# A change to a kernel

A Trainium2 kernel in Tile for eight cores. Each change is traced through the code before it is run; then its result is given, and at the end why.

## The inputs

From the reference program:

~~~python
kernel_name = 'mk_sandwich_d1_jaxref_r4_d56d23'
~~~

The reference program's inputs, by name, type and shape, before any split over the cores:

~~~text
L0_attn_x: bfloat16 [4, 1024, 512]
L0_attn_Wq: bfloat16 [512, 512]
L0_attn_Wk: bfloat16 [512, 128]
L0_attn_Wv: bfloat16 [512, 128]
L0_attn_Wo: bfloat16 [512, 512]
L0_ffn_gate_w: bfloat16 [64, 512]
L0_ffn_gate_up_proj: bfloat16 [64, 512, 384]
L0_ffn_down_proj: bfloat16 [64, 192, 512]
L0_ffn_shared_gate_w: bfloat16 [384, 512]
L0_ffn_shared_up_w: bfloat16 [384, 512]
L0_ffn_shared_down_w: bfloat16 [512, 384]
~~~

## The kernel

This version passes the check below. Parts that the changes do not touch are left out, as marked.

~~~python
import numpy as np
import concourse.bass as bass
import concourse.tile as tile
from concourse import mybir
from concourse.kernels.custom_comms.mesh import tile_mesh_allgather_device, tile_mesh_alltoall_device
G = [list(range(8))]
W8 = ("core_a", "core_b", "hbm")
BF = mybir.dt.bfloat16
F32 = mybir.dt.float32
I32 = mybir.dt.int32
U32 = mybir.dt.uint32
ALU = mybir.AluOpType
ACTF = mybir.ActivationFunctionType
AX = mybir.AxisListType
NB, S, D, E, CAP, I_, SI = 4, 1024, 512, 64, 128, 192, 384
T = NB * S
# ... lines 17 to 27 left out
def _tables():
# ... lines 29 to 31 left out
    fr = np.outer(np.arange(S, dtype=np.float32), inv)
    c, s = np.cos(fr), np.sin(fr)
    rope = np.zeros((128, S), np.float32)
    for h in range(4):
        for d in range(16):
            rope[32 * h + d] = c[:, d // 2]
            rope[32 * h + 16 + d] = (-1.0 if d % 2 == 0 else 1.0) * s[:, d // 2]
# ... lines 39 to 63 left out
    return rope.astype(bf), big, small
def kernel(tc: tile.TileContext, ins: dict, outs: list) -> None:
# ... lines 66 to 83 left out
    ):
        xs = cp.tile([128, NB, D], BF, name="xs")
# ... lines 86 to 92 left out
        for b in range(1, NB):
            nc.sync.dma_start(out=xs[:, b, :], in_=xv[:, b, :])
        ident, tri, rep = big[:, 0:128], big[:, 128:256], big[0:32, 256:384]
        hsel = big[:, 384:388]
        neg = big[:, 388:516]
        selb = big[:, 516:516 + 1024].rearrange("p (b s) -> p b s", b=8)
        diag = big[:, 1540:1540 + 64]
        iota16 = big[:, 1604:1620]
        lt8 = big[:, 1620:1684].rearrange("p (e f) -> p e f", e=8)
        iota1 = big[:, 1684:1812]
        wks = cp.tile([128, 4, 16], BF, name="wks")
        nc.scalar.dma_start(out=wks[:], in_=wk[:, :].rearrange("(k p) c -> p k c", p=128))
        wb = cp.tile([128, 4, 48], BF, name="wb")
        nc.scalar.dma_start(out=wb[:, :, 32:48], in_=wv[:, :].rearrange("(k p) c -> p k c", p=128))
        rope = cp.tile([128, S], BF, name="rope")
        nc.scalar.dma_start(out=rope[:], in_=rope_d[:, :])
        ropk = cp.tile([48, S], BF, name="ropk")
        nc.scalar.dma_start(out=ropk[0:32, :], in_=rope_d[0:32, :])
        mhalf = cp.tile([128, 4], F32, name="mhalf")
        nc.gpsimd.memset(mhalf[:], -0.5)
        nc.vector.memset(ropk[32:48, :], 1.0)
        wa = cp.tile([128, 4, 4, 32], BF, name="wa")
        wqv = wqs[:].rearrange("p k (h d) -> p (k h) d", h=4)
        wav = wa[:].rearrange("p k h d -> p (k h) d")
        nc.gpsimd.tensor_copy(wav[:, :, 0:16], wqv)
        nc.gpsimd.tensor_copy(wav[:, :, 16:32:2], wqv[:, :, 1:16:2])
        nc.gpsimd.tensor_copy(wav[:, :, 17:32:2], wqv[:, :, 0:16:2])
        nc.gpsimd.tensor_copy(wb[:, :, 0:16], wks[:])
        nc.gpsimd.tensor_copy(wb[:, :, 16:32:2], wks[:, :, 1:16:2])
        nc.gpsimd.tensor_copy(wb[:, :, 17:32:2], wks[:, :, 0:16:2])
        xtab = dp.tile([T + 128, D], BF, name="xtab")
# ... lines 124 to 147 stand in the diff
                nc.tensor.transpose(ps[:, k, :], src[:, 128 * k:128 * k + 128], ident)
            o = wp.tile([128, 4, 128], BF, name=name, bufs=bufs)
            nc.vector.tensor_copy(o[:], ps[:])
            return o
        state = [dict() for _ in range(NB)]
        mv0 = cp.tile([128, NB, 2], F32, name="mv0")
        r0 = cp.tile([128, NB], F32, name="r0")
        ve0 = cp.tile([128, NB], F32, name="ve0")
        xTs = []
        for grp in ((0,), (1, 2, 3)):
            lo, hi = grp[0], grp[-1] + 1
            for b in grp:
                st6 = wp.tile([128, 6], F32, name="st6")
                nc.vector.bn_stats(st6[:], xs[:, b, :])
                nc.vector.bn_aggr(mv0[:, b, :], st6[:])
            nc.vector.tensor_scalar(ve0[:, lo:hi], mv0[:, lo:hi, 1], EPS, None, ALU.add)
            nc.gpsimd.tensor_tensor(r0[:, lo:hi], ve0[:, lo:hi], mhalf[:, lo:hi], ALU.pow)
            for b in grp:
                xn = wp.tile([128, D], BF, name="xn")
                nc.vector.tensor_scalar(xn[:], xs[:, b, :], mv0[:, b, 0:1], r0[:, b:b + 1], ALU.subtract, ALU.mult)
                xTs.append(transpose4(xn, "xT", bufs=4))
        for b in range(NB):
            xall = wp.tile([128, 8, 512], BF, name="xall", tag="b8", bufs=4)
            tile_mesh_allgather_device(tc, xall[:], xTs[b][:].rearrange("p k t -> p (k t)"),
                                       "R p f -> S p R f", replica_groups=G)
            state[b]["xall"] = xall
        xl = state[3]["xall"]
        small = cp.tile([128, 40], F32, name="small")
        wos = cp.tile([128, 4, D], BF, name="wos")
        gws = cp.tile([64, D], BF, name="gws")
        sgs = [pp.tile([128, D], BF, name=f"sg{c}", tag="xg", bufs=10) for c in range(3)]
        sus = [pp.tile([128, D], BF, name=f"su{c}", tag="xg", bufs=10) for c in range(3)]
        sds = [pp.tile([128, SI], BF, name=f"sd{c}", tag="xg", bufs=10) for c in range(4)]
        gus = cp.tile([128, 8, 4, SI], BF, name="gus")
        dns = cp.tile([96, 8, 2, D], BF, name="dns")
        zer = cp.tile([128, 1, D], BF, name="zer")
# ... lines 184 to 187 left out
        for b in range(NB):
# ... lines 189 to 191 left out
            vps.append(vp)
        sentinel = dp.tile([128, 2], BF, name="sentinel")
        hold = nc.sync.dma_start(out=sentinel[:, :], in_=xl[:, 7, 0:2])
        with tc.issue_after(hold.ins):
# ... lines 196 to 200 left out
            for c in range(3):
                nc.sync.dma_start(out=sgs[c][:], in_=sg[128 * c:128 * c + 128, :])
                nc.sync.dma_start(out=sus[c][:], in_=su[128 * c:128 * c + 128, :])
# ... lines 204 to 207 left out
                    nc.sync.dma_start(out=gus[:, e, k], in_=gup[e, 128 * k:128 * k + 128, :])
                for k in range(2):
                    nc.sync.dma_start(out=dns[:, e, k], in_=dwn[e, 96 * k:96 * k + 96, :])
            nc.sync.dma_start(out=xtab[T:T + 128, :], in_=zer[:, 0, :])
            for i in range(12):
                nc.sync.dma_start(out=ptab[256 * i:256 * (i + 1), :].rearrange("(k p) d -> p k d", p=128),
                                  in_=zer[:].to_broadcast([128, 2, D]))
            nc.sync.dma_start(out=ptab[T:T + 128, :], in_=zer[:, 0, :])
        sgT = cp.tile([128, 4, SI], BF, name="sgT")
        suT = cp.tile([128, 4, SI], BF, name="suT")
        sdT = cp.tile([128, 3, D], BF, name="sdT")
        gwT = cp.tile([128, 4, E], BF, name="gwT")
        def wT_gate():
            ps = misc([128, 4, 64], BF)
            for k in range(4):
                nc.tensor.transpose(ps[:, k, :], gws[:, 128 * k:128 * k + 128], ident[0:64, 0:64])
            nc.vector.tensor_copy(gwT[:], ps[:])
        def wT_up(src, dst, k):
            ps = misc([128, 3, 128], BF)
            for c in range(3):
                nc.tensor.transpose(ps[:, c, :], src[c][:, 128 * k:128 * k + 128], ident)
            nc.vector.tensor_copy(dst[:, k, :], ps[:].rearrange("p c t -> p (c t)"))
        def wT_down(k):
            ps = misc([128, 4, 128], BF)
            for c in range(4):
                nc.tensor.transpose(ps[:, c, :], sds[c][:, 128 * k:128 * k + 128], ident)
            nc.vector.tensor_copy(sdT[:, k, :], ps[:].rearrange("p c t -> p (c t)"))
        def qkv_units(b):
            st = state[b]
            st["qp"] = wp.tile([128, S], BF, name="qp")
# ... lines 238 to 259 stand in the diff
                nc.tensor.matmul(pk[:], rep, st["kb"][0:32, sl], start=True, stop=True)
                nc.vector.tensor_scalar(st["kp"][:, sl], pk[:], 1.0, 0.0, ALU.mult, ALU.max,
                                        accum_out=st["km"][:, n:n + 1])
            def vrow(n):
                pv = misc([128, 4, 16], F32)
                for j in range(4):
                    jj = 4 * n + j
                    nc.tensor.matmul(pv[:, j, :], st["kb"][32:48, 128 * jj:128 * jj + 128], ident[32:48, 32:48],
                                     start=True, stop=True)
                nc.vector.tensor_copy(vps[b][:, 4 * n:4 * n + 4, 0:16], pv[:])
            def bound():
                qp, kp, km = st["qp"], st["kp"], st["km"]
                ex = wp.tile([128, 5], F32, name="exb")
                nc.vector.tensor_scalar(qp[:], qp[:], 1.0, 0.0, ALU.mult, ALU.max, accum_out=ex[:, 0:1])
                nc.vector.tensor_scalar(qp[:], qp[:], 1.0, 0.0, ALU.mult, ALU.min, accum_out=ex[:, 1:2])
                nc.vector.tensor_scalar(kp[:], kp[:], 1.0, 0.0, ALU.mult, ALU.min, accum_out=ex[:, 2:3])
                nc.vector.scalar_tensor_tensor(ex[:, 3:4], ex[:, 1:2], -1.0, ex[:, 0:1], ALU.mult, ALU.max)
                nc.vector.tensor_tensor(km[:, 0:1], km[:, 0:1], km[:, 1:2], ALU.max)
                nc.vector.scalar_tensor_tensor(ex[:, 4:5], ex[:, 2:3], -1.0, km[:, 0:1], ALU.mult, ALU.max)
                bd = wp.tile([128, 1], BF, name="bd")
                nc.vector.tensor_tensor(bd[:], ex[:, 3:4], ex[:, 4:5], ALU.mult)
                st["bd"] = bd
            def flag():
                pf = misc([1, 4], F32)
                nc.tensor.matmul(pf[:], st["bd"][:], hsel, start=True, stop=True)
                fx = wp.tile([1, 1], F32, name="fx")
                nc.vector.tensor_reduce(fx[:], pf[:], AX.X, ALU.max)
# ... lines 287 to 295 stand in the diff
                js = [0, 1, 2, 3] if J == 0 else [4, 0, 5, 1, 6, 2, 7, 3]
                for n, j in enumerate(js):
                    steps.append((b, J, j, n == 0, n == len(js) - 1))
        accs = {}
        def s_exp(b, J, j, first, last):
            st = state[b]
            qp, kp = st["qp"], st["kp"]
            qo = 128 * max(0, j - 4 * J)
            pts = []
            for hp in range(2):
                sp = psS.tile([128, 2, 512], F32, name="sp", tag="sp")
                for hh in range(2):
                    h = 2 * hp + hh
                    hs = slice(32 * h, 32 * h + 32)
                    nc.tensor.matmul(sp[:, hh, qo:512], kp[hs, 128 * j:128 * j + 128],
                                     qp[hs, 512 * J + qo:512 * J + 512], start=True, stop=(j < 4 * J),
                                     skip_group_check=True)
                if j >= 4 * J:
                    for hh in range(2):
                        nc.tensor.matmul(sp[:, hh, qo:qo + 128], ident, neg, start=False, stop=True,
                                         skip_group_check=True)
                pt = pp.tile([128, 2, 512], BF, name="pt", bufs=5)
                nc.scalar.activation(pt[:, :, qo:512], sp[:, :, qo:512], ACTF.Exp, scale=0.25)
                pts.append(pt)
            return pts, qo
        def pv_step(b, J, j, first, last, pts, qo):
            if first:
                accs[(b, J)] = psA.tile([128, 512], F32, name="acc", tag="acc")
            acc = accs[(b, J)]
            for h in range(4):
# ... lines 326 to 331 left out
        def exact_attention(b):
            st = state[b]
            qp, kp, on = st["qp"], st["kp"], st["on"]
            fl = nc.values_load(st["fl"][0:1, 0:1], min_val=0, max_val=1)
            with tc.If(fl > 0):
                sc = wp.tile([128, 2, 1024], F32, name="sc", tag="b8", bufs=4)
                pb = wp.tile([128, 4, 1024], BF, name="pb", tag="b8", bufs=4)
                ssb, kcol = sc[:, 0], sc[:, 1]
                prob, pT, bias = pb[:, 0], pb[:, 1].rearrange("p (j q) -> p j q", j=8), pb[:, 2]
# ... lines 341 to 343 left out
                with tc.For_i(0, 8) as i:
                    nc.vector.tensor_scalar(bias, kcol, qi[:], -1.0e30, ALU.is_gt, ALU.mult)
                    for h in range(4):
                        qh = pb[:, 3, 128 * h:128 * h + 128]
                        nc.vector.tensor_scalar(qh, qp[:, bass.ds(i * 128, 128)], hsel[:, h:h + 1], None, ALU.mult)
# ... lines 349 to 351 left out
                        nc.vector.tensor_tensor(ssb, sp[:].rearrange("p n c -> p (n c)"), bias, ALU.add)
# ... lines 353 to 361 left out
                        for j in range(8):
                            nc.tensor.matmul(po[:], pT[:, j, :], vps[b][:, j, :], start=(j == 0), stop=(j == 7))
                        rx = wp.tile([128, 1], F32, name="rx", bufs=1)
                        nc.vector.reciprocal(rx[:], po[:, 16:17])
                        nc.vector.tensor_scalar(on[:, bass.ds(i, 1), h, :], po[:, 0:16].unsqueeze(1), rx[:], None, ALU.mult)
                    nc.vector.tensor_scalar(qi[:], qi[:], 128.0, None, ALU.add)
        def norm_out(b, J):
            st = state[b]
            if "on" not in st:
                st["on"] = wp.tile([128, 8, 4, 16], BF, name="on")
            on, asb = st["on"], st["asb"]
            ps = misc([128, 4, 4, 32], F32)
            for i in range(4):
                nc.tensor.matmul(ps[:, i].rearrange("p h d -> p (h d)"), asb[:, 128 * i:128 * i + 128], ident,
                                 start=True, stop=True)
            rc = wp.tile([128, 4, 4, 1], F32, name="rc")
            nc.vector.reciprocal(rc[:], ps[:, :, :, 16:17])
            nc.vector.tensor_tensor(on[:, 4 * J:4 * J + 4], ps[:, :, :, 0:16],
                                    rc[:].to_broadcast([128, 4, 4, 16]), ALU.mult)
            if J == 1:
                exact_attention(b)
                of = wp.tile([128, 8, 64], BF, name="of")
                tile_mesh_alltoall_device(tc, of[:], on[:].rearrange("p i h d -> p i (h d)"), replica_groups=G)
                st["of"] = of
        mws = cp.tile([128, NB, 8, 16], BF, name="mws")
        def post_units(b):
            st = state[b]
            def u1():
                st["oT"] = transpose4(st["of"][:].rearrange("p r f -> p (r f)"), "oT")
            def u2():
# ... lines 392 to 404 stand in the diff
            def u4():
                xn2 = wp.tile([128, D], BF, name="xn2")
                nc.vector.tensor_scalar(xn2[:], st["z"][:], st["mv2"][:, 0:1], st["r2"][:], ALU.subtract, ALU.mult)
                st["xn2"] = xn2
                if b == NB - 1:
                    st["xa"] = wp.tile([128, 8, D], BF, name="xa", tag="b8", bufs=4)
                    dst = st["xa"][:]
                else:
                    dst = xtab[S * b:S * b + S, :].rearrange("(r p) f -> p r f", p=128)
                tile_mesh_allgather_device(tc, dst, xn2[:], "R p f -> S p R f", replica_groups=G,
                                           stream="last" if b == NB - 1 else None)
            def u4b():
                st["x2T"] = transpose4(st["xn2"], "xT", bufs=4)
            def u5():
                pg = misc([128, E], F32)
                for k in range(4):
                    nc.tensor.matmul(pg[:], st["x2T"][:, k, :], gwT[:, k, :], start=(k == 0), stop=(k == 3))
                lg = wp.tile([128, E + 2], F32, name="lg")
                nc.vector.memset(lg[:, E:E + 2], -3.0e38)
                nc.vector.tensor_copy(lg[:, 0:E], pg[:])
                m8 = wp.tile([128, 8], F32, name="m8")
                nc.vector.max(m8[:], lg[:, 0:E])
                nm = wp.tile([128, 1], F32, name="nm")
                nc.vector.tensor_scalar(nm[:], m8[:, 0:1], -1.0, None, ALU.mult)
                nc.vector.memset(m8[:, 6:8], -3.0e38)
                lr = wp.tile([128, E + 2], F32, name="lr")
                nc.vector.match_replace(lr[:], m8[:], lg[:], 3.0e38)
                mw = wp.tile([128, 8, 16], BF, name="mw")
                lrv = lr[:, 0:E].rearrange("p (r e) -> p r e", r=8)
                nc.vector.tensor_scalar(mw[:, :, 0:8], lrv, 1.0e38, None, ALU.is_ge)
# ... lines 435 to 438 left out
            def u6():
# ... lines 440 to 445 left out
            return [(0, .22, .33, u1), (1.2, .85, .75, u2), (1.5, 0, 1.35, u3), (1.5, 0, .46, u4), (1.2, .22, .33, u4b), (1.2, .15, .75, u5), (1.5, 0, .3, u6)]
        def shared_units(b):
            st = state[b]
            def s1():
                st["pgt"] = misc([128, 3, 128], F32)
                for c in range(3):
                    for k in range(4):
                        nc.tensor.matmul(st["pgt"][:, c, :], sgT[:, k, 128 * c:128 * c + 128], st["x2T"][:, k, :],
# ... lines 454 to 457 left out
            def s2():
                put = misc([128, 3, 128], F32)
                for c in range(3):
                    for k in range(4):
                        nc.tensor.matmul(put[:, c, :], suT[:, k, 128 * c:128 * c + 128], st["x2T"][:, k, :],
                                         start=(k == 0), stop=(k == 3))
                tg = wp.tile([128, 3, 128], F32, name="tg", bufs=1)
                nc.vector.scalar_tensor_tensor(tg[:], st["th"][:], 1.0, st["pgt"][:], ALU.add, ALU.mult)
# ... lines 466 to 470 left out
        def route_units(b, tail):
# ... lines 472 to 474 left out
            def r1():
                C = misc([128, 8, 8], F32)
# ... lines 477 to 486 left out
                nc.vector.tensor_scalar(pos[:], pos[:], 1, None, ALU.subtract)
# ... lines 488 to 494 left out
                if b + 1 < NB:
                    with nc.allow_low_precision("counts up to 32 are exact in bf16"):
                        ms = wp.tile([128, 8], BF, name="ms")
                        nc.vector.tensor_reduce(ms[:], M[:, :, 0:8].rearrange("p t e -> p e t"), AX.X, ALU.add)
                        if b:
                            nc.vector.tensor_tensor(ms[:], ms[:], msum[0][:], ALU.add)
# ... lines 501 to 507 left out
            def r2():
# ... lines 509 to 520 left out
            return [(4.5, .3, .8, r1), (1, 0, 1.1, r2a), (.5, 0, .8, r2)]
        def slots(b0, nb):
            Gp = misc([128, 3, 64], F32)
            n = 0
            for b in range(b0, b0 + nb):
                HIt = state[b]["HI"][:].rearrange("p (t e) a -> p t (e a)", t=8)
                LV = state[b]["LV"]
                for t in range(8):
                    nc.tensor.matmul(Gp[:], HIt[:, t, :], LV[:, t].rearrange("p v e b -> p v (e b)"),
                                     start=(n == 0), stop=(n == 8 * nb - 1))
                    n += 1
            gm = wp.tile([128, 3, 64], BF, name="gm")
            nc.vector.tensor_tensor(gm[:], Gp[:], diag.unsqueeze(1).to_broadcast([128, 3, 64]), ALU.mult)
            R = misc([128, 3, 8], F32)
            gmv = gm[:].rearrange("p v (e b) -> p b v e", b=8)
            for bb in range(8):
                nc.tensor.matmul(R[:], selb[:, bb, :], gmv[:, bb], start=(bb == 0), stop=(bb == 7))
            rs = wp.tile([128, 3, 8], F32, name="rsb")
            nc.vector.tensor_copy(rs[:], R[:])
            inv = wp.tile([128, 8], F32, name="inv")
            nc.vector.tensor_scalar(inv[:], rs[:, 0], 0.5, small[:, 1:2], ALU.is_lt, ALU.mult)
            ia = wp.tile([128, 8], F32, name="ia")
            nc.vector.scalar_tensor_tensor(ia[:], rs[:, 0], 128.0, rs[:, 1], ALU.mult, ALU.add)
            idx = wp.tile([128, 8], U32, name="idx")
            nc.vector.scalar_tensor_tensor(idx[:], ia[:], -128.0, inv[:], ALU.add, ALU.add)
            wsl = wp.tile([128, 8], F32, name="wsl")
            nc.vector.tensor_scalar(wsl[:], rs[:, 2], 0.5, None, ALU.mult)
            return idx, wsl, rs
        def gathers(idx):
            xgs = []
            for e in range(8):
                xg = pp.tile([128, D], BF, name="xg", tag="xg", bufs=10)
                nc.gpsimd.indirect_dma_start(xg[:], None, xtab[:, :], bass.IndirectOffsetOnAxis(ap=idx[:, e:e + 1], axis=0))
                xgs.append(xg)
            return xgs
        def expert_pieces(n, trans, xT, wsl, outs, wid):
            gu, hd = {}, {}
            def up(e, half):
                if half == 0:
                    gu[e] = psS.tile([96, 4, 128], F32, name="gu", tag="sp")
                for c in (2 * half, 2 * half + 1):
# ... lines 562 to 564 left out
                if half == 0:
# ... lines 566 to 568 left out
            def hidden(e):
                tg = wp.tile([96, 2, 128], F32, name="etg")
                nc.vector.scalar_tensor_tensor(tg[:], hd[e][:], 1.0, gu[e][:, 0:2, :], ALU.add, ALU.mult)
# ... lines 572 to 574 left out
            def down(e):
# ... lines 576 to 578 left out
                if e % 2 == 0:
                    outs.append(pp.tile([128, 2, 512], BF, name="eo", tag="pt", bufs=5))
                nc.scalar.activation(outs[-1][:, e % 2, :], po[:], ACTF.Copy, scale=wsl[:, e:e + 1])
            pieces = [lambda: trans(0)] if trans else []
            for e in range(n):
                if trans and e < n - 1:
                    pieces.append(lambda e=e: trans(e + 1))
                pieces.append(lambda e=e: up(e, 0))
                pieces.append(lambda e=e: up(e, 1))
                if e:
                    pieces.append(lambda e=e: (down(e - 1), hidden(e)))
                else:
                    pieces.append(lambda e=e: hidden(e))
            pieces.append(lambda: down(n - 1))
            return pieces
        ae = {}
        def active_experts():
            ms = msum[0]
            c1 = misc([128, 8], F32)
            nc.tensor.matmul(c1[:], ones[:], ms[:], start=True, stop=True)
            act = wp.tile([128, 8], F32, name="act", bufs=1)
            nc.vector.tensor_scalar(act[:], c1[:], CAP - 0.5, None, ALU.is_lt)
            t64 = wp.tile([128, 8, 8], F32, name="t64", bufs=1)
            nc.vector.tensor_tensor(t64[:], lt8, act[:].unsqueeze(1).to_broadcast([128, 8, 8]), ALU.mult)
            rk = wp.tile([128, 8], F32, name="rk", bufs=1)
            nc.vector.tensor_reduce(rk[:], t64[:], AX.X, ALU.add)
            nc.vector.scalar_tensor_tensor(rk[:], act[:], -100.0, rk[:], ALU.mult, ALU.add)
            ia = wp.tile([128, 8], F32, name="iam", bufs=1)
            nc.vector.tensor_scalar(ia[:], iota16[:, 0:8], 100.0, None, ALU.subtract)
            P = cp.tile([128, 8, 8], BF, name="P")
            nc.vector.tensor_tensor(P[:], rk[:].unsqueeze(1).to_broadcast([128, 8, 8]),
                                    ia[:].unsqueeze(2).to_broadcast([128, 8, 8]), ALU.is_equal)
            ids = cp.tile([128, 9], I32, name="ids")
            with nc.allow_low_precision("one-hot sums of small integers"):
                nc.vector.tensor_tensor(t64[:], P[:], iota16[:, 0:8].unsqueeze(1).to_broadcast([128, 8, 8]), ALU.mult)
                nc.vector.tensor_reduce(ids[:, 0:8], t64[:], AX.X, ALU.add)
                nc.vector.tensor_reduce(ids[:, 8:9], act[:], AX.X, ALU.add)
                nc.vector.tensor_tensor(t64[:], P[:], ms[:].unsqueeze(1).to_broadcast([128, 8, 8]), ALU.mult)
                msr = cp.tile([128, 8], BF, name="msr")
                nc.vector.tensor_reduce(msr[:], t64[:], AX.X, ALU.add)
            ae["P"], ae["ids"], ae["msr"] = P, ids, msr
        def first_slots():
            ae["sl1"] = slots(0, 3)
        def first_gathers():
            ae["xg1"] = gathers(ae["sl1"][0])
        def positions(g):
            M = mws[:, NB - 1]
            gs = slice(4 * g, 4 * g + 4)
            tm = wp.tile([128, 16, 4, 8], BF, name="tm", bufs=1)
            nc.vector.tensor_tensor(tm[:], M.rearrange("p t (v e) -> p (t v) e", v=2).unsqueeze(2).to_broadcast([128, 16, 4, 8]),
                                    ae["P"][:, gs, :].unsqueeze(1).to_broadcast([128, 16, 4, 8]), ALU.mult)
            mr = wp.tile([128, 8, 2, 4], BF, name="mr2", bufs=1)
            with nc.allow_low_precision("one-hot selection is exact"):
                nc.vector.tensor_reduce(mr[:].rearrange("p t v a -> p (t v) a"), tm[:], AX.X, ALU.add)
            C = misc([128, 8, 4], F32)
            nc.tensor.matmul(C[:], ones[:], ae["msr"][:, gs].unsqueeze(1).to_broadcast([128, 8, 4]),
                             start=True, stop=False, skip_group_check=True)
            nc.tensor.matmul(C[:], tri, mr[:, :, 0, :], start=False, stop=False, skip_group_check=True)
            for t in range(7):
                nc.tensor.matmul(C[:, t + 1:8, :], ones[:], mr[:, t:t + 1, 0, :].to_broadcast([128, 7 - t, 4]),
                                 start=False, stop=(t == 6), skip_group_check=True)
# ... lines 640 to 647 stand in the diff
            oh = []
            for t in range(8):
                if t % 2 == 0:
                    o2 = wp.tile([128, 2, 4, 128], BF, name=f"oh{t}", tag=("qp", "kp")[t // 4])
                o = o2[:, t % 2]
                for a in range(4):
                    nc.vector.tensor_scalar(o[:, a, :], iota1, pos[:, t, a:a + 1], None, ALU.is_equal)
                oh.append(o)
                for k in range(4):
                    nc.tensor.matmul(gp[k // 2][:, k % 2, :], xa[:, t, 128 * k:128 * k + 128],
                                     o.rearrange("p a s -> p (a s)"), start=(t == 0), stop=(t == 7))
            xk = []
            for k in range(4):
                xt = pp.tile([128, 512], BF, name=f"xk{k}", tag="xg", bufs=10)
                if k % 2:
                    nc.scalar.copy(xt[:], gp[k // 2][:, k % 2, :])
                else:
                    nc.vector.tensor_copy(xt[:], gp[k // 2][:, k % 2, :])
                xk.append(xt)
            ws = misc([128, 4], F32)
            for a in range(4):
                for t in range(8):
                    nc.tensor.matmul(ws[:, a:a + 1], oh[t][:, a, :], mr[:, t, 1, a:a + 1], start=(t == 0), stop=(t == 7))
            wsl = wp.tile([128, 4], F32, name="wsl2", bufs=1)
            nc.vector.tensor_scalar(wsl[:], ws[:], 0.5, None, ALU.mult)
            dt = {}
            def disp(a):
                ps = misc([128, 8, 128], BF)
                for t in range(8):
# ... lines 677 to 685 stand in the diff
            for n, pc in enumerate(pieces):
                pc()
                if n % 3 == 0 and len(dt) < 4:
                    disp(len(dt))
            for t2 in range(4):
                sp = psS.tile([128, 2, 512], F32, name="cmb", tag="sp")
                for h in range(2):
                    for a in range(4):
                        nc.tensor.matmul(sp[:, h, :], dt[a][:, 2 * t2 + h, :], eo[a // 2][:, a % 2, :],
                                         start=(a == 0), stop=(a == 3))
                if g == 0:
                    nc.vector.tensor_copy(part[:, 2 * t2, :], sp[:, 0, :])
                    nc.scalar.copy(part[:, 2 * t2 + 1, :], sp[:, 1, :])
                else:
                    nc.vector.tensor_tensor(part[:, 2 * t2:2 * t2 + 2, :], part[:, 2 * t2:2 * t2 + 2, :], sp[:], ALU.add)
        def scatter(idx, outs, e):
            nc.gpsimd.indirect_dma_start(ptab[:, :], bass.IndirectOffsetOnAxis(ap=idx[:, e:e + 1], axis=0),
                                         outs[e // 2][:, e % 2, :], None, compute_op=ALU.add)
        def collect(b, src):
            pr = wp.tile([128, 8, D], BF, name="pr", tag="b8", bufs=4)
            tile_mesh_alltoall_device(tc, pr[:], src, replica_groups=G, stream=(None, "f1", "f2", "last")[b])
            state[b]["pr"] = pr
        def final(b):
            st = state[b]
            pr = st["pr"]
            ps = misc([128, 512], F32)
            for k in range(3):
# ... lines 713 to 719 stand in the diff
            nc.vector.scalar_tensor_tensor(cc[:], mv[:, 0:1], rr[:], st["mr"][:], ALU.mult, ALU.add)
            yo = wp.tile([128, D], BF, name="yo")
            nc.vector.tensor_scalar(yo[:], y[:], cc[:], None, ALU.subtract)
            ya = wp.tile([128, 8, D], BF, name="ya", tag="b8", bufs=4)
            tile_mesh_allgather_device(tc, ya[:], yo[:], "R p f -> S p R f", replica_groups=G,
                                       stream=(None, "f1", "f2", "last")[b])
            nc.sync.dma_start(out=out[b], in_=ya[:])
        class Chain:
            def __init__(self, units, start=0.0):
# ... lines 729 to 735 stand in the diff
                    dve -= d
                    if ch.u:
                        ch.ready = now + ch.u[0][0]
                        if ch.u[0][0] > 0 and ch not in force:
# ... lines 740 to 756 stand in the diff
            for i, stp in enumerate(steps):
                b, J, j, first, last = stp
                k = i % 12
                if k == 0 and b:
                    run_chains([qch], now, 0, 0, force=[qch])
# ... lines 762 to 774 stand in the diff
                if norm:
                    norm_out(*norm)
                    pe, dve = pe - .25, dve - 1.0
                norm = prev[0][:2] if prev is not None and prev[0][4] else None
                now += 1.3 * dur[k]
                prev = cur
            pv_step(*prev[0], *prev[1])
# ... lines 782 to 789 stand in the diff
            def halves(b):
                s1, s2 = (u[3] for u in shared_units(b))
# ... lines 792 to 833 stand in the diff
~~~

## The check

Each version is built for the chip and then run in the instruction-level simulator with its race detector on. The run must end, and the outputs must be finite and agree with the reference within bounds. A version can fail by a data race, a semaphore race, a deadlock, NaN or inf, wrong values, a read of memory that it has not written, or a refusal by the build. The simulator fills memory that was never written with NaN and refuses most reads of bytes that still belong to an earlier tile. Tile gives a tile its slot at its first write; tiles of one tag take their slots in the order in which the code first writes them, while other ready work may be reordered; a deadlock over slots is found when the kernel is built.

## Change 1, to the kernel above

~~~diff
--- before.py
+++ after.py
@@ -124,24 +124,27 @@
         ptab = dp.tile([T + 128, D], BF, name="ptab")
         def misc(shape, dt):
             return psM.tile(shape, dt, name="m", tag="m")
-        def rstd(var, n, name):
-            r = wp.tile([128, n], F32, name=name)
-            ve = wp.tile([128, n], F32, name=name + "e")
-            q = wp.tile([128, n], F32, name=name + "q")
+        def rstd(var, name, pool):
+            r = wp.tile([128, 1], F32, name=name)
+            ve = wp.tile([128, 1], F32, name=name + "e")
             nc.vector.tensor_scalar(ve[:], var, EPS, None, ALU.add)
+            if pool:
+                nc.gpsimd.tensor_tensor(r[:], ve[:], mhalf[:, 0:1], ALU.pow)
+                return r
+            q = wp.tile([128, 1], F32, name=name + "q")
             nc.vector.tensor_scalar(q[:].bitcast(I32), ve[:].bitcast(I32), 1, None, ALU.arith_shift_right)
             nc.vector.tensor_scalar(r[:].bitcast(I32), q[:].bitcast(I32), -1, 0x5F3759DF, ALU.mult, ALU.add)
-            for _ in range(3):
-                nc.vector.tensor_tensor(q[:], r[:], r[:], ALU.mult)
-                nc.vector.scalar_tensor_tensor(q[:], q[:], -0.5, ve[:], ALU.mult, ALU.mult)
-                nc.vector.scalar_tensor_tensor(r[:], q[:], 1.5, r[:], ALU.add, ALU.mult)
+            for c in (3.0, 12.0, 768.0):
+                nc.vector.tensor_scalar(q[:], r[:], r[:], ve[:], ALU.mult, ALU.mult)
+                nc.vector.scalar_tensor_tensor(r[:], q[:], c, r[:], ALU.subtract, ALU.mult)
+            nc.vector.tensor_scalar(r[:], r[:], -1.0 / 8192, None, ALU.mult)
             return r
-        def lnstats(src, name):
+        def lnstats(src, name, pool=False):
             st = wp.tile([128, 6], F32, name=name + "s")
             nc.vector.bn_stats(st[:], src)
             mv = wp.tile([128, 2], F32, name=name + "mv")
             nc.vector.bn_aggr(mv[:], st[:])
-            return mv, rstd(mv[:, 1:2], 1, name + "r")
+            return mv, rstd(mv[:, 1:2], name + "r", pool)
         def transpose4(src, name, bufs=2):
             ps = misc([128, 4, 128], BF)
             for k in range(4):
@@ -238,22 +241,29 @@
             st["kb"] = wp.tile([48, S], BF, name="kb")
             st["kp"] = wp.tile([128, S], BF, name="kp")
             st["km"] = wp.tile([128, 2], F32, name="km")
-            def kv(n):
+            half = {}
+            def kv(n, hf):
                 xa = st["xall"][:].rearrange("p r (k t) -> p k r t", k=4)
                 sl = slice(512 * n, 512 * n + 512)
-                pb = misc([48, 512], F32)
-                for k in range(4):
+                if hf == 0:
+                    half["k"] = misc([48, 512], F32)
+                pb = half["k"]
+                for k in (2 * hf, 2 * hf + 1):
                     nc.tensor.matmul(pb[:].rearrange("p (r t) -> p r t", r=4), wb[:, k, :],
                                      xa[:, k, 4 * n:4 * n + 4, :], start=(k == 0), stop=(k == 3))
-                nc.vector.tensor_tensor(st["kb"][:, sl], pb[:], ropk[:, sl], ALU.mult)
-            def q(n):
+                if hf:
+                    nc.vector.tensor_tensor(st["kb"][:, sl], pb[:], ropk[:, sl], ALU.mult)
+            def q(n, hf):
                 xa = st["xall"][:].rearrange("p r (k t) -> p k r t", k=4)
                 sl = slice(512 * n, 512 * n + 512)
-                ps = misc([128, 512], F32)
-                for k in range(4):
+                if hf == 0:
+                    half["q"] = misc([128, 512], F32)
+                ps = half["q"]
+                for k in (2 * hf, 2 * hf + 1):
                     nc.tensor.matmul(ps[:].rearrange("p (r t) -> p r t", r=4), wa[:, k].rearrange("p h d -> p (h d)"),
                                      xa[:, k, 4 * n:4 * n + 4, :], start=(k == 0), stop=(k == 3))
-                nc.vector.tensor_tensor(st["qp"][:, sl], ps[:], rope[:, sl], ALU.mult)
+                if hf:
+                    nc.vector.tensor_tensor(st["qp"][:, sl], ps[:], rope[:, sl], ALU.mult)
             def krep(n):
                 sl = slice(512 * n, 512 * n + 512)
                 pk = misc([128, 512], F32)
@@ -287,9 +297,14 @@
                 fl = wp.tile([1, 1], I32, name="fl")
                 nc.vector.tensor_scalar(fl[:], fx[:], 4.0 * MAX_SCORE, None, ALU.is_gt)
                 st["fl"] = fl
-            return [(0, .85, .6, lambda: kv(0)), (.01, .85, .6, lambda: q(0)), (1, .45, .73, lambda: (krep(0), vrow(0))),
-                    (.01, .85, .6, lambda: kv(1)), (.01, .85, .6, lambda: q(1)), (1, .45, .73, lambda: (krep(1), vrow(1))),
-                    (.01, 0, .8, bound), (1, .1, .2, flag)]
+            units = []
+            for n in range(2):
+                for hf in range(2):
+                    units.append((0, .43, .6 * hf, lambda n=n, hf=hf: kv(n, hf)))
+                for hf in range(2):
+                    units.append((0, .43, .6 * hf, lambda n=n, hf=hf: q(n, hf)))
+                units += [(.5, .22, .6, lambda n=n: krep(n)), (0, .22, .13, lambda n=n: vrow(n))]
+            return units + [(0, 0, .8, bound), (1, .1, .2, flag)]
         steps = []
         for b in range(NB):
             for J in range(2):
@@ -392,13 +407,13 @@
                 ps = misc([128, 512], F32)
                 for k in range(4):
                     nc.tensor.matmul(ps[:], st["oT"][:, k, :], wos[:, k, :], start=(k == 0), stop=(k == 3))
-                st["mv"], st["r"] = lnstats(ps[:], "lna")
+                st["mv"], st["r"] = lnstats(ps[:], "lna", b == NB - 1)
                 st["y"] = ps
             def u3():
                 z = cp.tile([128, D], F32, name=f"z{b}")
                 nc.vector.scalar_tensor_tensor(z[:], st["y"][:], st["r"][:], xs[:, b, :], ALU.mult, ALU.add)
                 st["z"] = z
-                st["mv2"], st["r2"] = lnstats(z[:], "lnb")
+                st["mv2"], st["r2"] = lnstats(z[:], "lnb", b == NB - 1)
                 mr = cp.tile([128, 1], F32, name=f"mr{b}")
                 nc.vector.tensor_tensor(mr[:], st["mv"][:, 0:1], st["r"][:], ALU.mult)
                 st["mr"] = mr
@@ -640,8 +655,11 @@
             pos = wp.tile([128, 8, 4], F32, name="pos2", bufs=1)
             nc.vector.tensor_tensor(pos[:], C[:], mr[:, :, 0, :], ALU.mult)
             return mr, pos
-        def last_round(g, part):
+        def last_round(g, part, fill):
             st = state[NB - 1]
+            ids = ae["ids"]
+            reg = [nc.values_load(ids[0:1, 4 * g + a:4 * g + a + 1], engines={mybir.EngineType.PE}, min_val=0, max_val=7)
+                   for a in range(4)]
             mr, pos = positions(g)
             xa = st["xa"]
             gp = [psS.tile([128, 2, 512], F32, name="gp", tag="sp") for _ in range(2)]
@@ -677,9 +695,11 @@
                     nc.tensor.transpose(ps[:, t, :], oh[t][:, a, :], ident)
                 dt[a] = wp.tile([128, 8, 128], BF, name=f"dt{a}", tag=("kb", "LV")[a // 2], bufs=(2, 3)[a // 2])
                 nc.vector.tensor_copy(dt[a][:], ps[:])
-            ids = ae["ids"]
-            reg = [nc.values_load(ids[0:1, 4 * g + a:4 * g + a + 1], engines={mybir.EngineType.PE}, min_val=0, max_val=7)
-                   for a in range(4)]
+            if fill:
+                for e in range(2, 8):
+                    fill(4)
+                    scatter(sl1[0], eo1, e)
+                fill(1)
             eo = []
             pieces = expert_pieces(4, None, lambda a, k: xk[k][:, 128 * a:128 * a + 128], wsl, eo,
                                    lambda a: bass.ds(reg[a], 1))
@@ -713,7 +733,7 @@
                 nc.tensor.matmul(ps[:], st["hs"][:, k, :], sdT[:, k, :], start=(k == 0), stop=False)
             for q in range(8):
                 nc.tensor.matmul(ps[:], ident, pr[:, q, :], start=False, stop=(q == 7))
-            mv, rr = lnstats(ps[:], "lnf")
+            mv, rr = lnstats(ps[:], "lnf", b == NB - 1)
             y = wp.tile([128, D], F32, name="y")
             nc.vector.scalar_tensor_tensor(y[:], ps[:], rr[:], st["z"][:], ALU.mult, ALU.add)
             cc = wp.tile([128, 1], F32, name="cc")
@@ -729,7 +749,7 @@
                 self.u, self.ready = list(units), start + units[0][0]
         def run_chains(chains, now, pe, dve, force=()):
             for ch in list(chains):
-                while ch.u and (ch in force or (ch.ready <= now and pe > 0 and dve > 0)):
+                while ch.u and (ch in force or (ch.ready <= now and pe >= .7 * ch.u[0][1] and dve >= .7 * ch.u[0][2])):
                     _, p, d, fn = ch.u.pop(0)
                     fn()
                     pe -= p
@@ -740,17 +760,17 @@
                             break
             return pe, dve
         wunits = [(0, .15, .3, wT_gate)]
-        wunits += [(0, .2, .3, lambda s_=s_, d_=d_, k=k: wT_up(s_, d_, k)) for s_, d_ in ((sgs, sgT), (sus, suT)) for k in range(4)]
-        wunits += [(0, .22, .35, lambda k=k: wT_down(k)) for k in range(3)]
+        wtail = [lambda s_=s_, d_=d_, k=k: wT_up(s_, d_, k) for s_, d_ in ((sgs, sgT), (sus, suT)) for k in range(4)]
+        wtail += [lambda k=k: wT_down(k) for k in range(3)]
         dur = [1.8, 1.4, .95, .55, 1.8, 1.8, 1.4, 1.8, .95, 1.8, .55, 1.8]
         eng = {mybir.EngineType.PE, mybir.EngineType.Activation, mybir.EngineType.DVE, mybir.EngineType.Pool}
         with tc.manual_schedule(engines=eng):
             u0 = qkv_units(0)
-            for u in u0[:6]:
+            for u in u0[:-2]:
                 u[3]()
             now, pe, dve = 0.0, 0.0, 0.0
             u1q = qkv_units(1)
-            qch = Chain(u0[6:] + [(2, *u1q[0][1:])] + u1q[1:], 2.0)
+            qch = Chain(u0[-2:] + [(2, *u1q[0][1:])] + u1q[1:], 2.0)
             wch = Chain(wunits, 18.0)
             low = [wch]
             prev = norm = None
@@ -762,13 +782,11 @@
                     if b + 1 < NB:
                         qch = Chain(qkv_units(b + 1), now + 4.0)
                     pch = post_units(b - 1) + route_units(b - 1, False)
-                    if b == 3:
-                        pch += [(.01, .02, 1.5, active_experts), (.01, .8, 1.2, first_slots), (.01, 0, 0, first_gathers)]
-                    low = low[:-1] + [Chain(pch, now + 4.0)] + low[-1:]
+                    low = low + [Chain(pch, now + 4.0)]
                 cur = (stp, s_exp(*stp))
                 if prev is not None:
                     pv_step(*prev[0], *prev[1])
-                pe = min(pe, .3) + max(0, 1.1 * dur[k] - .75)
+                pe = min(pe, .4) + max(0, 1.1 * dur[k] - .75)
                 dve = min(dve, .5) + 1.1 * dur[k]
                 pe, dve = run_chains([qch] + low, now, pe, dve)
                 low = [c for c in low if c.u]
@@ -782,8 +800,17 @@
             norm_out(3, 1)
             for c in low:
                 run_chains([c], now, 0, 0, force=[c])
-            sl1, xg1 = ae["sl1"], ae["xg1"]
             eo1, xT1 = [], {}
+            u1, u2, u3, u4, u4b, u5, u6 = (u[3] for u in post_units(3))
+            sl1 = slots(0, 3)
+            for w in wtail:
+                w()
+            u1()
+            u2()
+            u3()
+            u4()
+            xg1 = gathers(sl1[0])
+            active_experts()
             def trans1(e):
                 xT1[e] = transpose4(xg1[e], "xgT")
             bg = expert_pieces(8, trans1, lambda e, k: xT1[e][:, k, :], sl1[1], eo1, lambda e: e)
@@ -792,42 +819,31 @@
                 return [s1, s2]
             for b in range(3):
                 bg += halves(b)
+            wn = 0
             def fillbg(n):
                 for _ in range(n):
                     if bg:
                         bg.pop(0)()
-            u1, u2, u3, u4, u4b, u5, u6 = (u[3] for u in post_units(3))
-            fillbg(4)
-            u1()
-            fillbg(1)
-            u2()
-            fillbg(3)
-            u3()
-            fillbg(4)
-            u4()
             u4b()
-            scatter(sl1[0], eo1, 0)
-            fillbg(1)
             u5()
-            fillbg(3)
-            scatter(sl1[0], eo1, 1)
             u6()
-            fillbg(8)
-            scatter(sl1[0], eo1, 2)
+            nact = nc.values_load(ae["ids"][0:1, 8:9], min_val=0, max_val=8)
+            fillbg(5)
+            for e in range(2):
+                fillbg(4)
+                scatter(sl1[0], eo1, e)
+            part = wp.tile([128, 8, D], BF, name="part", tag="b8", bufs=4)
+            last_round(0, part, fillbg)
             fillbg(len(bg))
+            for b in range(3):
+                collect(b, ptab[S * b:S * b + S, :].rearrange("(r p) f -> p r f", p=128))
+            with tc.If(nact > 4):
+                last_round(1, part, None)
+            collect(3, part[:])
             h1, h2 = halves(3)
             h1()
             h2()
-            nact = nc.values_load(ae["ids"][0:1, 8:9], min_val=0, max_val=8)
-            part = wp.tile([128, 8, D], BF, name="part", tag="b8", bufs=4)
-            last_round(0, part)
-            for e in range(3, 8):
-                scatter(sl1[0], eo1, e)
-            with tc.If(nact > 4):
-                last_round(1, part)
-            collect(3, part[:])
-            for b in range(3):
-                collect(b, ptab[S * b:S * b + S, :].rearrange("(r p) f -> p r f", p=128))
+            final(0)
+            final(1)
+            final(2)
             final(3)
-            for b in range(3):
-                final(b)
~~~

### Trace

1. The diff, hunk by hunk.
- `rstd`/`lnstats`: new Newton form on `[128,1]` tiles, and a Pool `pow` branch reading `mhalf[:, 0:1]`.
- `qkv_units`: `kv` and `q` split in two halves, their PSUM tile (tag "m") kept open in `half`; the unit list becomes 14 entries.
- `post_units` u2/u3 and `final`: `b == NB - 1` selects Pool.
- `last_round`: PE registers loaded earlier; `fill` runs background pieces and scatters 2 to 7.
- `run_chains`: new admission thresholds. `wunits` keeps only the gate, the rest goes to `wtail`; `pch` loses the expert units; `low` is reordered.
- Tail: `slots`, `wtail`, u1 to u4, `gathers` and `active_experts` move. `collect(0..2)` now stands before the conditional second round, `halves(3)` after it, and finals run 0 to 3. Touched tags: "b8" (4 slots), "xg" (10), "pt" (5), "m", "sp".

2. Is the rescaled Newton still a reciprocal root? With n = r(1.5 - 0.5vr²), trip one gives (vr² - 3)r = -2·n1. Trip two: q = 4v·n1², and (q - 12)(-2·n1) = 16·n2. Trip three: q = 256v·n2², and (q - 768)(16·n2) = -8192·n3. The last line multiplies by `-1.0 / 8192`, giving n3. The two pointer scalars `r[:]` and `ve[:]` are both F32, as the Trainium skill's Vector scalar-operand rule requires.

3. The Pool branch reads `ve` and `mhalf`, both in SBUF, with `mhalf` filled by `nc.gpsimd.memset(mhalf[:], -0.5)`. No PSUM operand reaches GpSimd. Legal.

4. Do the split halves accumulate correctly? Half 0 runs k = 0, 1 with start at k = 0; half 1 runs k = 2, 3 with stop at k = 3. The tile is the same, `half["k"]` or `half["q"]`, and lambdas bind `n=n, hf=hf`. `u0[:-2]` runs twelve units, leaving bound and flag for `qch`. The forced run at `k == 0` completes `qch` before batch b is used.

5. Can the open half starve tag "m"? The count of `psM` buffers is left out. Two concurrent long holders are possible in principle: an open half, and `st["y"]` between u2 and u3, with `norm_out` as a third. If a half is stuck, then pe < .301 or dve < .42, while u2 needs pe ≥ .595 and dve ≥ .525, so u2 cannot start behind a stuck half.
Conversely, times within a batch are k2 4.16, k4 6.11, k5 8.45, k6 10.79, k7 12.61. From a clean start `kv(0,0)` opens at k2; `kv(0,1)` and both `q(0)` halves run at k4; krep, vrow and both `kv(1)` halves at k5; `q(1,0)` at k6. At k7 `q(1,1)` leaves pe .825, so u2 runs then, with no half left to open. A leftover chain mostly delays u2 further. No three-way hold appears.

6. Is `gwT` written before u5(0)? `wch` starts at 18.0 and needs pe ≥ .105 and dve ≥ .21; step k11 of batch 0 adds 1.23 and 1.98. u5(0) cannot come before batch 1. Closed.

7. Scatter indices against pieces. Expert pieces: index 0 is trans(0), group e is 4e+1 to 4e+4, group 7 is 29 to 31, and down(7) is 32. Halves are 33 to 38. `fillbg(5)` reaches 4; the next two fours reach 8 and 12, giving down(0) and down(1) ahead of scatters 0 and 1. In `last_round`, 13 to 16 gives down(2), and so on to 25 to 28 with down(5); 29 to 32 gives down(6) and down(7); 33 to 36 are halves. Every `outs[e // 2]` exists before its scatter.
`fill(1)` runs index 37, which is s1(2), so `pgt` stays open across the round's pieces. That is one held tile beside transient ones, and s2 already needs two at once. Closed.

8. "xg": `wtail` consumes all 10 weight tiles before `gathers` takes 8. By index 12, trans(3) is done, so 4 gathered tiles remain when `xk` takes 4: 8 of 10. "pt": `eo1[0]` is finished by scatter 1, leaving three plus two `eo` tiles, 5 of 5. "sp": at index 12 hidden(2) is done, so no `gu` is open when both `gp` tiles are written. All fit.

9. Registers: `active_experts()` writes `ids` before `last_round` loads it. `msum[0]` is complete after the forced `low` chains. Both order correctly.

10. "b8", `bufs=4`, in order of first write in the tail:
- `xa` in u4 of batch 3;
- `part` in round 0;
- `pr` of `collect(0)`;
- `pr` of `collect(1)`;
- `pr` of `collect(2)`.
The `xall` tiles are spent, and `sc`/`pb` end inside `exact_attention`. Which slot does the fifth tile get? `xa` is read again by `last_round(1, part, None)` through `xa[:, t, 128 * k:...]`. `part` is read and written there, then read by `collect(3, part[:])`. `pr` 0 is read first in `final(0)`, and `pr` 1 in `final(1)`. All four owners release only after code that follows `collect(2)`.

11. Before the change, `last_round(1)` and `collect(3)` came first, with `pr` 3 and `pr` 0 taking the two free slots; `xa` and `part` were already past their last reader when `pr` 1 and `pr` 2 came. The four slots sufficed then.

12. Can the conditional round overtake `collect(2)`? It writes no new "b8" tile, so the tag's order alone does not hold it back. However, the region is under `tc.manual_schedule(engines=eng)` with PE, Activation, DVE and Pool, which by its name and use keeps those queues in written order. `tc.If(nact > 4)` is one discrete unit, and `nact` is loaded with no engine list. If any part of the all-to-all sits on one of those queues, such as Pool, the If stands behind an instruction waiting for the slot that only the If or later work frees. That is a cycle, found at build. The body of `tile_mesh_alltoall_device` is not printed; if it issues only from the free queue, the If can go first and the cycle opens.

13. Afterwards: `ya` of `final(0)` would take a slot after `xa` and `part` are gone, and `halves(3)` precedes `final(3)`. No further fault there.

14. Weighing: arithmetic, indices and the other tags close. The remaining fault is five "b8" tiles in four slots, with every release written behind the fifth tile's first write. The likeliest first failure is a slot deadlock reported by the build; the doubt is the queue that the collective uses.

Verdict before the run: it deadlocks (chance of passing: 27 in 100).

### Result

The version deadlocked.

~~~text
concourse.bass_interp.DeadlockException: Deadlock detected!
Tile pr_3542 (needed by I-3545, InstRemoteDMABroadcastHostgenTriggerAnt from custom_comms/mesh.py::135) is waiting for a slot of tag 'b8' of pool 'work' (bufs=4); all of that tag's slots are held by part_2875, pr_3527, pr_3534, xa_2653.
If the tiles on a line above must be live at the same time, raise bufs= for their tag or give some of them another tag.
Core 0, ins I-3546, InstRegisterAlu from custom_comms/mesh.py::135 deadlocked waiting for instruction I-3545, InstRemoteDMABroadcastHostgenTriggerAnt from custom_comms/mesh.py::135 to start in instruction I-3546
Core 0, ins I-3548, InstRemoteDMABroadcastHostgenTriggerAnt from custom_comms/mesh.py::144 deadlocked waiting for instruction I-3545, InstRemoteDMABroadcastHostgenTriggerAnt from custom_comms/mesh.py::135 to complete in instruction I-3548
Core 0, ins I-3548, InstRemoteDMABroadcastHostgenTriggerAnt from custom_comms/mesh.py::144 deadlocked waiting for instruction I-3546, InstRegisterAlu from custom_comms/mesh.py::135 to start in instruction I-3548
Core 0, ins I-3549, InstRemoteWaitInc from custom_comms/mesh.py::156 deadlocked waiting for instruction I-3548, InstRemoteDMABroadcastHostgenTriggerAnt from custom_comms/mesh.py::144 to complete in instruction I-3549
Core 0, ins I-3549, InstRemoteWaitInc from custom_comms/mesh.py::156 deadlocked waiting for instruction I-3545, InstRemoteDMABroadcastHostgenTriggerAnt from custom_comms/mesh.py::135 to start in instruction I-3549
Core 0, ins I-3550, BassTileConditionalBlock from kernel.py::840 deadlocked waiting for instruction I-3549, InstRemoteWaitInc from custom_comms/mesh.py::156 to start in instruction I-3550
Core 0, ins I-3916, InstRemoteDMABroadcastHostgenTriggerAnt from custom_comms/mesh.py::135 deadlocked waiting for instruction I-3545, InstRemoteDMABroadcastHostgenTriggerAnt from custom_comms/mesh.py::135 to start in instruction I-3916
[cut]
~~~

## Trying a fix

Step 10 found it: pr_3542 is the tile of collect(2), and I-3545 waits behind xa_2653, part_2875, pr_3527 and pr_3534. The If is I-3550. Moving only collect(2) behind collect(3) frees xa_2653 for the fourth pr and then part_2875 for the fifth.

~~~diff
--- before.py
+++ after.py
@@ -836,9 +836,10 @@
             last_round(0, part, fillbg)
             fillbg(len(bg))
-            for b in range(3):
+            for b in range(2):
                 collect(b, ptab[S * b:S * b + S, :].rearrange("(r p) f -> p r f", p=128))
             with tc.If(nact > 4):
                 last_round(1, part, None)
             collect(3, part[:])
+            collect(2, ptab[S * 2:S * 2 + S, :].rearrange("(r p) f -> p r f", p=128))
             h1, h2 = halves(3)
             h1()
~~~

Before the If, xa, part and two pr tiles fill the four slots. collect(3) takes xa's slot after the If, collect(2) takes part's after collect(3) has read it, and each ya takes the slot of the pr its final has already read. No tile is added. The remaining risk is a fault hidden behind the deadlock, in the early registers, the tail's collectives or the Pool roots; round 0 is written before the stuck tile, which makes a slot fault there unlikely. Chance of passing: 80 in 100.

The patched version passed the check.

The pass confirms the slot order: the patch cures the deadlock, though it was not run on a chip. "frees xa_2653 for the fourth pr" miscounts: the `If` frees it, and the tile of `collect(3)` is the third `pr`, that of `collect(2)` the fourth. The patch gives up sending `collect(2)` ahead of the `If`. Nothing tests the change's other hunks alone.

## Why change 1 failed

Tile gives a tile its slot at its first write, so no more than four "b8" tiles, the new one included, may still have later readers that wait behind that first write, as they do here, where `manual_schedule` keeps the `If` behind the collective and the finals behind the `If`. The reads inside the `If` count as later readers. Before the change, the `If` and `collect(3)` stood ahead of the other collects, so `xa` and `part` were past their last readers when further slots were needed.

On a chip. The build stops while the instructions are being ordered, so no program exists and nothing reaches a chip.

The trace in hindsight. The trace's verdict was right, and so was the forecast that the patched version would pass. Step 10 decided it. Step 12 left open whether the conditional block could overtake `collect(2)`; the message settles that, since the block waits for the collective's `InstRemoteWaitInc` to start.

Step 13 leaves out the tile of `collect(3)`: even if the block had gone first, that tile would have come sixth, written while `part` and the `pr` tiles of collects 0 to 2 still had readers written later. Its "No further fault there" did not follow for the failing version. The patched version avoids this, because `collect(2)` stands behind `collect(3)`.

Step 8 overcounts "pt": scatters 2 to 7 are written before the round's `eo` tiles, so no `eo1` tile has a reader written later and "three plus two" does not hold. Its conclusion that the tag fits stands.

Step 5 leaned on the unprinted `psM` count, step 8 on the unprinted "sp" count and step 9 on the unprinted `msum` lines. The pass fits what they conclude, but does not prove their arguments.

To carry over. When a collect or other tile-writing call is moved ahead of a conditional block, list the tag's tiles in order of first write, with the last reader of each, and check that no more than `bufs` are live at any point. Count the reads inside the conditional block as readers written after the moved call.
